# A change to a kernel

A Trainium2 kernel in raw Bass. Each change is traced through the code before it is run; then its result is given, and at the end why.

## The inputs

From the reference program:

~~~python
kernel_name = 'mk_seq_postln_d1_jaxref_r4_944a29'
_drawn_inputs = setup_inputs
def setup_inputs(seed: int=0):
    np.random.seed(seed)
    _w = jnp.asarray
    def _L0_attn_setup():
        import jax, jax.numpy as jnp
        import numpy as np
        BATCH, SEQ, D_MODEL, N_HEADS, D_HEAD = (2, 512, 512, 16, 128)
        ATTN_SCALE = np.sqrt(D_HEAD).astype(np.float32)
        IGNORE = jnp.float32(-100000.0)
        key = jax.random.key(seed)
        ks = jax.random.split(key, 5)
        init = 1.0 / np.sqrt(D_MODEL)
        return {'x': jax.random.normal(ks[0], (BATCH, SEQ, D_MODEL), jnp.float32), 'W_Q': jax.random.normal(ks[1], (N_HEADS, D_MODEL, D_HEAD), jnp.float32) * init, 'W_K': jax.random.normal(ks[2], (N_HEADS, D_MODEL, D_HEAD), jnp.float32) * init, 'W_V': jax.random.normal(ks[3], (N_HEADS, D_MODEL, D_HEAD), jnp.float32) * init, 'W_O': jax.random.normal(ks[4], (N_HEADS, D_HEAD, D_MODEL), jnp.float32) * init, 'b_Q': jnp.zeros((N_HEADS, D_HEAD), jnp.float32), 'b_K': jnp.zeros((N_HEADS, D_HEAD), jnp.float32), 'b_V': jnp.zeros((N_HEADS, D_HEAD), jnp.float32), 'b_O': jnp.zeros((D_MODEL,), jnp.float32)}
    _L0_attn_in = _L0_attn_setup()
    def _L0_ffn_setup():
        import jax, jax.numpy as jnp
        import numpy as np
        D_MODEL = 512
        D_FF = 2048
        def absmean_quant(w):
            scale = jnp.mean(jnp.abs(w))
            mask = (jnp.abs(w) >= scale * 0.7).astype(w.dtype)
            return jnp.sign(w) * mask
        key = jax.random.key(seed)
        k_x, k_w1, k_w2 = jax.random.split(key, 3)
        x = jax.random.normal(k_x, (4, 1024, D_MODEL), dtype=jnp.float32)
        w1 = jax.random.normal(k_w1, (D_FF, D_MODEL), dtype=jnp.float32)
        b1 = jnp.zeros((D_FF,), dtype=jnp.float32)
        w2 = jax.random.normal(k_w2, (D_MODEL, D_FF), dtype=jnp.float32)
        b2 = jnp.zeros((D_MODEL,), dtype=jnp.float32)
        return {'x': x, 'w1': w1, 'b1': b1, 'w2': w2, 'b2': b2}
    _L0_ffn_in = _L0_ffn_setup()
    _d = {'L0_attn_x': _L0_attn_in['x'], 'L0_attn_W_Q': _L0_attn_in['W_Q'], 'L0_attn_W_K': _L0_attn_in['W_K'], 'L0_attn_W_V': _L0_attn_in['W_V'], 'L0_attn_W_O': _L0_attn_in['W_O'], 'L0_attn_b_Q': _L0_attn_in['b_Q'], 'L0_attn_b_K': _L0_attn_in['b_K'], 'L0_attn_b_V': _L0_attn_in['b_V'], 'L0_attn_b_O': _L0_attn_in['b_O'], 'L0_ffn_w1': _L0_ffn_in['w1'], 'L0_ffn_b1': _L0_ffn_in['b1'], 'L0_ffn_w2': _L0_ffn_in['w2'], 'L0_ffn_b2': _L0_ffn_in['b2']}
    _x0 = _d['L0_attn_x']
    _d['L0_attn_x'] = jax.random.normal(jax.random.fold_in(jax.random.key(seed), 1), (1, 2048, 512), dtype=_x0.dtype)
    del _x0
    return _d
def setup_inputs(seed=0):
    import zlib
    import numpy as np
    out = dict(_drawn_inputs(seed))
    spreads = {'L0_attn_b_Q': (0.0, 0.552),
     'L0_attn_b_K': (0.0, 0.8),
     'L0_attn_b_V': (0.0, 0.1),
     'L0_attn_b_O': (0.0, 0.1),
     'L0_ffn_b1': (0.0, 0.8),
     'L0_ffn_b2': (0.0, 0.8)}
    factors = {}
    for name, (base, spread) in spreads.items():
        noise = np.random.default_rng([zlib.crc32(name.encode()), seed]).standard_normal(out[name].shape)
        drawn = base * np.exp(spread * noise) if base else spread * noise
        out[name] = jnp.asarray(drawn.astype(out[name].dtype))
    for name, factor in factors.items():
        out[name] = (out[name] * factor).astype(out[name].dtype)
    return out
~~~

## The kernel

This version passes the check below. Parts that the changes do not touch are left out, as marked.

~~~python
from contextlib import ExitStack
import concourse.bass as bass
from concourse import mybir
F32 = mybir.dt.float32
F32R = mybir.dt.float32r
BF16 = mybir.dt.bfloat16
ALU = mybir.AluOpType
ACT = mybir.ActivationFunctionType
AX_X = mybir.AxisListType.X
P = 128
BANK = 512
EPS = 1e-5
MASKED = -1.0e5
GROUPS = 4
RING = 3
SRING = 4
PTRING = 4
UNITS = 60
HI_UNITS = 56
KTS = 40
EVENTS = 40
CARRY_U = 17
CARRY_K = 16
def event(g, j, b):
    return sum(4 * (n + 1) for n in range(g)) + j * (g + 1) + b
# ... lines 26 to 84 left out
def hi_index(order):
    units = [it[3] if it[0] == "kt" else it[2] for it in order if it[0] in ("q", "k", "vt", "v", "kt")]
    return {u: n for n, u in enumerate(units)}
class Map:
    ZONES = {"x": 64, "w": 18, "even": 24, "k": 16, "v": 16, "odd": 32, "pt": 16, "q": 16, "own": 5}
    def __init__(self, nc):
        self.nc, self.next = nc, {}
        at = -(-nc.sbuf_base // 64) * 64
        for zone, kib in self.ZONES.items():
            self.next[zone] = at
            at += kib * 1024
        self.start = dict(self.next)
        assert at <= nc.sbuf_usable_end
    def stage(self):
        self.next = {z: self.next[z] if z == "own" else a for z, a in self.start.items()}
    def put(self, zone, name, shape, dt=F32):
        size = 2 if dt == BF16 else 4
        for n in shape[1:]:
            size *= n
        t = self.nc.alloc_sbuf_tensor_at(name, shape, dt, offset=self.next[zone])
        self.next[zone] += -(-size // 32) * 32
        return t
def attention_stage(nc, sem, sbuf, banks, ident, H, T, DM, DH, xT, wq, wk, wv, bqkv, f1, f2, abs_sums, z_dram, rinv_dram):
    C = DM // P
    SCALE = float(DH) ** -0.5
    NEG = MASKED / SCALE
    assert DH == P and T == GROUPS * BANK and C == 4
    sb = sbuf.put
    x_hi = sb("x", "x_hi", [P, C, T], F32R)
    x_lo = sb("x", "x_lo", [P, C, T], F32R)
# ... lines 115 to 120 left out
    vt = sb("q", "vt", [P, BANK])
    probs_even = sb("even", "probs_even", [P, GROUPS, 3 * BANK])
    probs_odd = sb("odd", "probs_odd", [P, GROUPS, 4 * BANK])
# ... lines 124 to 127 left out
    w_raw = sb("w", "w_raw", [P, 3, C, DH])
    w_hi = sb("w", "w_hi", [P, 3, C, DH], F32R)
    w_lo = sb("w", "w_lo", [P, 3, C, DH], F32R)
    b_raw = sb("own", "b_raw", [P, 4])
# ... lines 132 to 141 left out
    rinv = sb("own", "rinv", [P, GROUPS])
    probs = [probs_even, probs_odd]
    score, ring, z_ps = banks[0:SRING], banks[SRING:SRING + RING], banks[SRING + RING]
    x_loaded = [sem(f"x_loaded{g}") for g in range(GROUPS)]
    x_hi_ready = sem("x_hi_ready")
    x_lo_ready = sem("x_lo_ready")
    first_w_loaded = sem("first_w_loaded")
    w_loaded = sem("w_loaded")
    w_part = sem("w_part")
    w_ready = sem("w_ready")
    consts = sem("consts")
    ring_full = sem("ring_full")
    ring_hi = sem("ring_hi")
    ring_lo = sem("ring_lo")
# ... lines 156 to 160 left out
    rinv_ready = sem("rinv_ready")
    rinv_saved = sem("rinv_saved")
    rinv_spread = sem("rinv_spread")
    z_stored = [sem(f"z_stored{n}") for n in range(2)]
    f_loaded = sem("f_loaded")
    f_summed = sem("f_summed")
    def load_weights(eng, h, loaded):
        for n, w in enumerate((wq, wk, wv)):
            eng.dma_start(w_raw[:, n, :, :], w[h, :, :].rearrange("(c p) e -> p c e", p=P)
                          ).then_inc(loaded, 16)
        eng.dma_start(b_raw[:, 0:3], bqkv[h, :, :]).then_inc(loaded, 16)
    def count(eng, s, per_head, h, n):
        if isinstance(h, int):
            if h * per_head + n > 0:
                eng.wait_ge(s, h * per_head + n)
        else:
            assert per_head + n > 0
            eng.wait_ge(s, h * per_head + n)
    def bank(first, u):
        return (u if first else u - CARRY_U) % RING
    def slot(first, m):
        return (m if first else m - CARRY_K) % PTRING
    def for_heads(eng, run):
        run(0, head_order(True), True)
        with eng.Fori(1, H) as h:
            run(h, head_order(False), False)
        run(H, tail_order(), False)
    LAST_VT = [it[2] for it in head_order(False) if it[0] == "vt"][-1] - CARRY_U
    last_vt = (H - 1) * UNITS + LAST_VT + 1
    def sync(sp, before_norm, before_tail):
        for g in range(GROUPS):
            blk = slice(g * BANK, (g + 1) * BANK)
            if g == 1:
                sp.wait_ge(first_w_loaded, 64)
            sp.dma_start(probs_odd[:, :, blk], xT.rearrange("(c p) t -> p c t", p=P)[:, :, blk]
                         ).then_inc(x_loaded[g], 16)
        f1_v, f2_v = (f.rearrange("(n p) d -> n p d", p=P) for f in (f1, f2))
        def load_ffn_slices(h):
            for n, f in enumerate((f1_v, f2_v)):
                count(sp, f_summed, 2, h, 0)
                sp.dma_start(f_raw[:, n, :], f[h, :, :]).then_inc(f_loaded, 16)
        def run(h, order, first):
            for it in order:
                if it[0] == "sum":
                    _, gp, carried = it
                    n = gp + 1 - (GROUPS if carried else 0)
                    count(sp, rinv_ready, GROUPS, h, n)
                    sp.dma_start(rinv_dram.rearrange("(p j) -> p j", p=P), rinv[:]).then_inc(rinv_saved, 16)
                    count(sp, rinv_saved, 16 * GROUPS, h, 16 * n)
                    sp.dma_start(rinv_all[:], rinv_dram.rearrange("(a q) -> a q", a=1).to_broadcast([P, BANK])
                                 ).then_inc(rinv_spread, 16)
                if it[0] == "norm":
                    _, gp, u, n = it
                    hz = h - 1 if gp == GROUPS - 1 else h
                    count(sp, ring_lo, UNITS, h, u + 1 - (0 if first else CARRY_U))
                    slot_z = gp % 2
                    sp.dma_start(z_dram[gp, :, :, hz, :].rearrange("i e q -> e i q"),
                                 z_out[:, slot_z, :].rearrange("e (i q) -> e i q", q=P)
                                 ).then_inc(z_stored[slot_z], 16)
        def run_last(h, order, first):
            run(h, order[:-1], first)
            sp.wait_ge(ring_lo, last_vt)
            before_norm(sp)
            run(h, order[-1:], first)
# ... lines 225 to 234 left out
    def gpsimd(pool):
# ... lines 236 to 241 left out
            pool.affine_select(out=m[:], in_=m[:], compare_op=ALU.not_equal, fill=1.0, base=0,
                               pattern=[[-1, P]], channel_multiplier=1).then_inc(consts, 1)
        pool.affine_select(out=mask_bf[:], in_=mask_bf[:], compare_op=ALU.is_ge, fill=NEG, base=0,
                           pattern=[[-1, P]], channel_multiplier=1).then_inc(consts, 1)
        def split(h):
            if isinstance(h, int):
                pool.wait_ge(first_w_loaded, 64)
            else:
                pool.wait_ge(w_loaded, h * 64)
            pool.tensor_tensor(b_cur[:, 0:3], b_raw[:, 0:3], zeros[:, 0:3], ALU.add).then_inc(w_part, 1)
            for n in range(3):
                pool.tensor_scalar(w_hi[:, n, :, :], w_raw[:, n, :, :], 1.0, 0.0, ALU.mult, ALU.add
                                   ).then_inc(w_part, 1)
                pool.wait_ge(w_part, h * 6 + (2 * n + 2))
                last = pool.tensor_tensor(w_lo[:, n, :, :], w_raw[:, n, :, :],
                                          w_hi[:, n, :, :].bitcast(F32), ALU.subtract)
                last.then_inc(w_part if n < 2 else w_ready, 1)
        split(0)
        with pool.Fori(1, H) as h:
            pool.wait_ge(w_part, h * 6)
            pool.wait_ge(w_ready, h)
            load_weights(pool, h, w_loaded)
            pool.wait_ge(ring_lo, (h - 1) * UNITS + (LAST_VT + 1))
            split(h)
    def scalar(act):
        def hi_part(out, src, bias=None):
            if bias is None:
                return nc.scalar.activation(out, src, ACT.Copy)
            return nc.scalar.activation(out, src, ACT.Identity, bias=bias)
        load_weights(act, 0, first_w_loaded)
        def x_part(g):
            blk = slice(g * BANK, (g + 1) * BANK)
            act.wait_ge(x_loaded[g], 16)
            hi_part(x_hi[:, :, blk], probs_odd[:, :, blk]).then_inc(x_hi_ready, 1)
        x_part(0)
        x_part(1)
        def run(h, order, first):
            off = 0 if first else CARRY_U
            for it in order:
                kind, g = it[0], it[1]
                if kind in ("q", "k", "vt", "v"):
                    u = it[2]
                    src = ring[bank(first, u)]
                    count(act, ring_full, UNITS, h, u + 1 - off)
                    if kind == "q":
                        i = hi_part(q_hi[:], src[:], b_cur[:, 0:1])
                    elif kind == "k":
                        i = hi_part(k_hi[:, g * BANK:(g + 1) * BANK], src[:], b_cur[:, 1:2])
                    elif kind == "vt":
                        i = hi_part(vt[:, 0:BANK // 2], src[:, 0:BANK // 2], b_cur[:, 2:3])
                    else:
                        i = hi_part(v_hi[:, g * BANK:(g + 1) * BANK], src[:])
                    i.then_inc(ring_hi, 1)
                    if first and kind == "v" and g == 0:
                        x_part(2)
                        x_part(3)
                elif kind == "kt":
                    _, _, kt, u, m, _ = it
                    c0 = max(0, kt - 4 * g) * P
                    count(act, ring_full, UNITS, h, u + 1 - off)
                    hi_part(pt_hi[:, slot(first, m), c0:], ring[bank(first, u)][:, c0:]
                            ).then_inc(ring_hi, 1)
                elif kind == "exp":
                    _, _, j, b, e = it
                    w = P * (j + 1) if b == g else BANK
                    hh = 4 * g + j + 1 - (16 if e < 0 else 0)
                    count(act, max_ready, 4 * GROUPS, h, hh)
                    nc.scalar.activation(probs[g % 2][:, j, b * BANK:b * BANK + w],
                                         score[e % SRING][:, 0:w], ACT.Exp,
                                         bias=neg_max[:, g % 2, j:j + 1], scale=SCALE,
                                         accum_out=sums[:, g % 2, j, b:b + 1]).then_inc(exp_done, 1)
        for_heads(act, run)
    def vector(dve):
        def x_part(g):
            blk = slice(g * BANK, (g + 1) * BANK)
            dve.wait_ge(x_hi_ready, g + 1)
            dve.tensor_tensor(x_lo[:, :, blk], probs_odd[:, :, blk], x_hi[:, :, blk].bitcast(F32),
                              ALU.subtract).then_inc(x_lo_ready, 1)
        x_part(0)
        x_part(1)
        def run(h, order, first):
            off = 0 if first else CARRY_U
            hi_off = 0 if first else CARRY_K
            hi = hi_index(order)
            for it in order:
                kind, g = it[0], it[1]
                if kind in ("q", "k", "vt", "v"):
# ... lines 329 to 341 left out
                        i = dve.tensor_scalar(vt[:, BANK // 2:], src[:, BANK // 2:], b_cur[:, 2:3], None,
                                              ALU.add)
                    else:
                        i = dve.tensor_tensor(v_lo[:, blk], src[:], v_hi[:, blk].bitcast(F32),
                                              ALU.subtract)
                    i.then_inc(ring_lo, 1)
                    if first and kind == "v" and g == 0:
                        x_part(2)
                        x_part(3)
                elif kind == "kt":
                    _, _, kt, u, m, _ = it
                    c0 = max(0, kt - 4 * g) * P
                    s = slot(first, m)
                    count(dve, ring_hi, HI_UNITS, h, hi[u] + 1 - hi_off)
                    dve.tensor_tensor(pt_lo[:, s, c0:], ring[bank(first, u)][:, c0:],
                                      pt_hi[:, s, c0:].bitcast(F32), ALU.subtract).then_inc(ring_lo, 1)
                elif kind == "norm":
                    _, gp, u, n = it
# ... lines 360 to 364 left out
                    dve.tensor_tensor(z_out[:, gp % 2, :].rearrange("e (j p) -> e j p", p=P),
                                      z_ps[:].rearrange("e (j p) -> e j p", p=P),
                                      rinv_all[:].rearrange("e (p j) -> e j p", p=P), ALU.mult
                                      ).then_inc(ring_lo, 1)
                elif kind == "s":
                    _, _, j, b, e = it
# ... lines 371 to 391 left out
                        else abs_sums[:, n, h:h + 1]
                    dve.tensor_reduce(column, f_raw[:, n, :], AX_X, ALU.add,
                                      apply_absolute_value=True).then_inc(f_summed, 1)
        for_heads(dve, run)
    def tensor(pe, fill):
        pe.wait_ge(consts, 7)
        def project(out, n, g):
            blk = slice(g * BANK, (g + 1) * BANK)
            for c in range(C):
                nc.tensor.matmul(out, w_hi[:, n, c, :], x_hi[:, c, blk], start=(c == 0), stop=False)
                nc.tensor.matmul(out, w_hi[:, n, c, :], x_lo[:, c, blk], start=False, stop=False)
                last = nc.tensor.matmul(out, w_lo[:, n, c, :], x_hi[:, c, blk], start=False,
                                        stop=(c == C - 1))
            return last
        def run(h, order, first):
            off = 0 if first else CARRY_U
            for it in order:
                kind, g = it[0], it[1]
                if kind in ("q", "k", "vt", "v"):
                    u = it[2]
                    out = ring[bank(first, u)]
                    if first and g == 0 and kind != "vt" and kind != "v":
                        pe.wait_ge(w_part, 3 if kind == "q" else 5)
                    if kind == ("vt" if first else "q") and g == 0:
                        pe.wait_ge(w_ready, h + 1)
                    if kind == "q" and first:
                        pe.wait_ge(x_lo_ready, g + 1)
                    count(pe, ring_lo, UNITS, h, u - RING + 1 - off)
                    if kind == "v":
                        u_vt = [x[2] for x in order if x[0] == "vt" and x[1] == g][0]
                        count(pe, ring_lo, UNITS, h, u_vt + 1 - off)
                        for t in range(GROUPS):
                            last = nc.tensor.transpose(out[:, t * P:(t + 1) * P],
                                                       vt[:, t * P:(t + 1) * P], ident[:])
                    else:
                        last = project(out[:], ("q", "k", "vt").index(kind), g)
                    last.then_inc(ring_full, 1)
                elif kind == "kt":
                    _, _, kt, u, m, carried = it
                    count(pe, ring_lo, UNITS, h, u - RING + 1 - off)
                    count(pe, exp_done, EVENTS, h, event(g, 3, kt // 4) + 1 + carried)
                    for j in range(max(0, kt - 4 * g), GROUPS):
                        last = nc.tensor.transpose(ring[bank(first, u)][:, j * P:(j + 1) * P],
                                                   probs[g % 2][:, j, kt * P:(kt + 1) * P], ident[:])
                    last.then_inc(ring_full, 1)
                elif kind == "fill":
                    fill(pe)
                elif kind == "pv":
# ... lines 440 to 448 left out
                    if end:
                        last.then_inc(ring_full, 1)
                elif kind == "s":
                    _, _, j, b, e = it
# ... lines 453 to 463 left out
                    if b == g:
                        last = nc.tensor.matmul(out[:, w - P:w], ident_bf[:], mask_bf[:], start=False,
                                                stop=True)
                    last.then_inc(score_full, 1)
        for_heads(pe, run)
    return dict(
# ... lines 470 to 473 left out
def post_norm(nc, dve, var, r0, t1, t2, rstd, chain, base, root, root_ready, turn):
    dve.wait_ge(root_ready, turn)
    dve.reciprocal(r0, root).then_inc(chain, 1)
    dve.wait_ge(chain, base + 1)
    dve.tensor_tensor(t1, r0, r0, ALU.mult).then_inc(chain, 1)
    dve.wait_ge(chain, base + 2)
    dve.tensor_tensor(t2, t1, var, ALU.mult).then_inc(chain, 1)
    dve.wait_ge(chain, base + 3)
    dve.tensor_scalar(t1, t2, -0.5, 1.5, ALU.mult, ALU.add).then_inc(chain, 1)
    dve.wait_ge(chain, base + 4)
    dve.tensor_tensor(rstd, t1, r0, ALU.mult).then_inc(chain, 1)
    dve.wait_ge(chain, base + 5)
def projection_stage(nc, sem, sbuf, banks, before, H, T, DM, F, x, wo, bo, w1T, w2T, abs_sums, w1_t, w2_t, z_dram,
                     x1_dram):
    TILES = T // P
    PAIRS = TILES // 2
    HALF = F * (DM // P) // PAIRS
    WO_PARTS = 8
    HP = H // WO_PARTS
    FILL = H // 4
# ... lines 494 to 497 left out
    zt_raw = sb("w", "zt_raw", [P, H, P])
    zt_hi = [None, None]
    zt_lo = [None, None]
    zt_hi[0] = sb("even", "zt_hi0", [P, H, P], F32R)
    zt_lo[0] = sb("even", "zt_lo0", [P, H, P], F32R)
    zt_hi[1] = sb("even", "zt_hi1", [P, H, P], F32R)
    zt_lo[1] = sb("k", "zt_lo1", [P, H, P], F32R)
# ... lines 505 to 526 left out
    z_loaded = sem("z_loaded")
    z_hi_ready = sem("z_hi_ready")
    z_lo_ready = sem("z_lo_ready")
# ... lines 530 to 553 left out
    w2_flat = w2_t[:].rearrange("p c d -> p (c d)")
    def after(eng, s, value, least):
        if least > 0:
            eng.wait_ge(s, value)
    def for_pairs(eng, pair, before_last=None):
        pair(0, 0)
        with eng.Fori(1, PAIRS - 1) as it:
            pair(it, 1)
        pair(PAIRS - 1, PAIRS - 1, before_last)
    def load_z(sp, i, least):
        after(sp, z_lo_ready, i, least)
        sp.dma_start(zt_raw[:], z_dram.rearrange("g i e h q -> (g i) e h q")[i, :, :, :]
                     ).then_inc(z_loaded, 16)
    def first_loads(sp):
        for n in range(WO_PARTS):
            if n >= 2:
                sp.wait_ge(wo_lo_ready, n - 1)
            sp.dma_start(wo_raw[:, n % 2, :, :], wo_v[:, n * HP:(n + 1) * HP, :]
                         ).then_inc(wo_loaded[n % 2], 16)
            if n == 1:
                sp.wait_ge(*before["group_stored"](0))
                load_z(sp, 0, 0)
    def second_loads(sp):
        sp.dma_start(bo_all[:], bo.rearrange("(a d) -> a d", a=1).to_broadcast([P, DM])
                     ).then_inc(bo_loaded, 16)
        load_z(sp, 1, 1)
    def sync(sp, before_last):
        sp.wait_ge(before["ring_lo"], before["all_heads_units"])
        sp.wait_ge(before["f_summed"], 2 * H)
        def pair(it, least, before_last=None):
            for p in range(2):
                if p == 1 and before_last:
                    before_last()
                i = it * 2 + p
                if isinstance(it, int) and i == 1:
                    for s in before["z_stored"]:
                        sp.wait_ge(s, before["stores"])
                if not (isinstance(it, int) and i in (0, TILES - 1)):
                    load_z(sp, i + 1, 2 * least + p + 1)
                after(sp, xb_ready, i - 1, 2 * least + p - 1)
                sp.dma_start(x_t[:, p, :], x_v[i, :, :]).then_inc(x_loaded[p], 16)
                after(sp, ternary, i, 2 * least + p)
                if p == 0:
                    sp.dma_start(f_raw[:], w1T[it, :, :]).then_inc(f_loaded, 16)
                else:
                    sp.dma_start(f_raw[:].rearrange("p (a d) -> p a d", d=DM), w2_v[it, :, :, :]
                                 ).then_inc(f_loaded, 16)
        for_pairs(sp, pair, before_last)
    def gpsimd(pool):
        def split(hi, lo, raw, hi_ready, lo_ready, count):
            pool.tensor_scalar(hi, raw, 1.0, 0.0, ALU.mult, ALU.add).then_inc(hi_ready, 1)
            pool.wait_ge(hi_ready, count)
            pool.tensor_tensor(lo, raw, hi.bitcast(F32), ALU.subtract).then_inc(lo_ready, 1)
        pool.wait_ge(before["ring_lo"], before["last_vt"])
        for n in range(WO_PARTS):
            pool.wait_ge(wo_loaded[n % 2], 16 * (n // 2 + 1))
            hs = slice(n * HP, (n + 1) * HP)
            split(wo_hi[:, hs, :], wo_lo[:, hs, :], wo_raw[:, n % 2, :, :], wo_hi_ready, wo_lo_ready, n + 1)
        pool.wait_ge(before["ring_lo"], before["all_heads_units"])
        pool.wait_ge(z_loaded, 16)
        split(zt_hi[0][:], zt_lo[0][:], zt_raw[:], z_hi_ready, z_lo_ready, 1)
        pool.wait_ge(bo_loaded, 16)
        def pair(it, least, before_last=None):
            for p in range(2):
                if p == 1 and before_last:
                    before_last()
                i = it * 2 + p
                pool.wait_ge(x_loaded[p], it * 16 + 16)
                after(pool, r_ready, i - 1, 2 * least + p - 1)
                pool.tensor_tensor(xb_t[:, p, :], x_t[:, p, :], bo_all[:], ALU.add).then_inc(xb_ready, 1)
                pool.wait_ge(x1_ready, i + 1)
                pool.dma_start(x1_v[i, :, :], x1_t[:, p, :]).then_inc(x1_stored[p], 16)
        for_pairs(pool, pair)
    def root_of(act, i):
        act.wait_ge(var_ready, i + 1)
        nc.scalar.activation(root, var, ACT.Sqrt).then_inc(root_ready, 1)
    def scalar(act, before_last):
        def z_part(i, p):
            act.wait_ge(z_loaded, i * 16 + 16)
            nc.scalar.activation(zt_hi[p][:], zt_raw[:], ACT.Copy).then_inc(z_hi_ready, 1)
        def pair(it, least, before_last=None):
            for p in range(2):
                if p == 1 and before_last:
                    before_last()
                i = it * 2 + p
                if not (isinstance(it, int) and i == TILES - 1):
                    after(act, out_full, i, 2 * least + p)
                    z_part(i + 1, 1 - p)
                if not (isinstance(it, int) and i == TILES - 1):
                    root_of(act, i)
        for_pairs(act, pair, before_last)
    def finish(dve, it, p, least):
        i = it * 2 + p
        post_norm(nc, dve, var, r0, t1, t2, rstd, ln_chain, i * 5, root, root_ready, i + 1)
        after(dve, x1_stored[p], it * 16, least)
        dve.tensor_scalar(x1_t[:, p, :], r_t[:], mv[:, 0, 0:1], rstd, ALU.subtract, ALU.mult
                          ).then_inc(x1_ready, 1)
    def vector(dve, before_last):
        def z_part(i, p):
            dve.wait_ge(z_hi_ready, i + 1)
            dve.tensor_tensor(zt_lo[p][:], zt_raw[:], zt_hi[p][:].bitcast(F32), ALU.subtract
                              ).then_inc(z_lo_ready, 1)
        def thresholds():
            dve.wait_ge(total_ready, 1)
            dve.tensor_scalar(thr[:], sum_ps, 1.0 / (F * DM), 0.7, ALU.mult, ALU.mult).then_inc(scale_ready, 1)
            dve.wait_ge(scale_ready, 1)
            dve.tensor_scalar(neg_thr[:], thr[:], -1.0, None, ALU.mult).then_inc(thr_ready, 1)
            dve.wait_ge(thr_ready, 1)
        dve.memset(ones[:], 1.0).then_inc(ones_ready, 1)
        dve.tensor_reduce(sums[:], abs_sums[:], AX_X, ALU.add).then_inc(sums_ready, 1)
        def pair(it, least, before_last=None):
            for p in range(2):
                if p == 1 and before_last:
                    before_last()
                i = it * 2 + p
                if not (isinstance(it, int) and i == TILES - 1):
                    z_part(i + 1, 1 - p)
                if isinstance(it, int) and i == 0:
                    thresholds()
                dve.wait_ge(out_full, i + 1)
                dve.wait_ge(xb_ready, i + 1)
                after(dve, x1_ready, i, 2 * least + p)
                dve.tensor_tensor(r_t[:], out_ps[p][:], xb_t[:, p, :], ALU.add).then_inc(r_ready, 1)
                dve.wait_ge(r_ready, i + 1)
                dve.bn_stats(st[:], r_t[:]).then_inc(ln_step, 1)
                dve.wait_ge(f_loaded, i * 16 + 16)
                dve.tensor_scalar(below[:], f_raw[:], neg_thr[:, p:p + 1], None, ALU.is_le
                                  ).then_inc(below_ready, 1)
                dve.wait_ge(ln_step, i * 2 + 1)
                dve.wait_ge(below_ready, i + 1)
                flat = (w1_flat, w2_flat)[p]
                dve.scalar_tensor_tensor(out=flat[:, bass.ds(it * HALF, HALF)], in0=f_raw[:],
                                         scalar=thr[:, p:p + 1], in1=below[:], op0=ALU.is_ge,
                                         op1=ALU.subtract).then_inc(ternary, 1)
                dve.bn_aggr(mv[:, 0, :], st[:]).then_inc(ln_step, 1)
                dve.wait_ge(ln_step, i * 2 + 2)
                dve.tensor_scalar(var, mv[:, :, 1], EPS, None, ALU.add).then_inc(var_ready, 1)
                if not (isinstance(it, int) and i == TILES - 1):
                    finish(dve, it, p, least)
        for_pairs(dve, pair, before_last)
    def tile_heads(pe, it, p, heads):
        for h in heads:
            if isinstance(it, int) and it == 0 and p == 0 and h % HP == 0:
                pe.wait_ge(wo_lo_ready, h // HP + 1)
            if isinstance(it, int) and it == 0 and p == 0 and h == 0:
                pe.wait_ge(z_lo_ready, 1)
            a_hi, a_lo = zt_hi[p][:, h, :], zt_lo[p][:, h, :]
            nc.tensor.matmul(out_ps[p][:], a_hi, wo_hi[:, h, :], start=(h == 0), stop=False)
            nc.tensor.matmul(out_ps[p][:], a_hi, wo_lo[:, h, :], start=False, stop=False)
            last = nc.tensor.matmul(out_ps[p][:], a_lo, wo_hi[:, h, :], start=False, stop=(h == H - 1))
            if h == H - 1:
                last.then_inc(out_full, 1)
    def tensor(pe, before_last):
        def pair(it, least, before_last=None):
            for p in range(2):
                if p == 1 and before_last:
                    before_last()
                i = it * 2 + p
                if isinstance(it, int) and i == 0:
                    tile_heads(pe, it, p, range(FILL, H))
                    pe.wait_ge(ones_ready, 1)
                    pe.wait_ge(sums_ready, 1)
                    nc.tensor.matmul(sum_ps, ones[:], sums[:], start=True, stop=True).then_inc(total_ready, 1)
                else:
                    pe.wait_ge(z_lo_ready, i + 1)
                    after(pe, r_ready, i - 1, 2 * least + p - 1)
                    tile_heads(pe, it, p, range(H))
        for_pairs(pe, pair, before_last)
# ... lines 722 to 726 left out
def ffn_stage(nc, sem, sbuf, banks, ident, b2_all, before, T, DM, F, w1_t, w2_t, b1T, b2, x1_dram, out):
    C = DM // P
    FT = F // P
    LAG = 3
    HRING = 4
# ... lines 732 to 769 left out
    def after(eng, s, value, least):
        if least > 0:
            eng.wait_ge(s, value)
    def for_groups(eng, group):
        group(0, 0)
        with eng.Fori(1, GROUPS - 1) as g:
            group(g, 1)
        group(GROUPS - 1, GROUPS - 1)
    def load_first(sp):
        for s in before["x1_stored"]:
            sp.wait_ge(s, 16 * GROUPS // 2)
        sp.dma_start(x1[:], x1_v[0, :, :, :]).then_inc(x1_loaded, 16)
    def sync(sp):
# ... lines 783 to 785 left out
        for s in before["x1_stored"]:
            sp.wait_ge(s, 16 * before["pairs"])
        def group(g, least):
            if not (isinstance(g, int) and g == GROUPS - 1):
                sp.wait_ge(t_lo, g * C + C)
                sp.wait_ge(x1b_ready, g * GROUPS + GROUPS)
                sp.dma_start(x1[:], x1_v[g + 1, :, :, :]).then_inc(x1_loaded, 16)
            for i in range(GROUPS):
                sp.wait_ge(y_ready, g * GROUPS + (i + 1))
                sp.dma_start(out_v[g, :, i, :], y_t[:, i, :]).then_inc(y_stored, 16)
        for_groups(sp, group)
        sp.wait_ge(y_stored, 16 * GROUPS * GROUPS)
    def gpsimd(pool):
        pool.wait_ge(before["out_full"], before["tiles"])
        pool.wait_ge(bias_loaded, 32)
        def group(g, least):
            pool.wait_ge(x1_loaded, g * 16 + 16)
            after(pool, r_ready, g * GROUPS, least)
            for i in range(GROUPS):
                last = pool.tensor_tensor(x1b[:, i, :], x1[:, i, :], b2_all[:], ALU.add)
                last.then_inc(x1b_ready, 1)
        for_groups(pool, group)
    def transposed_hi(act, g):
        for c in range(C):
            act.wait_ge(t_full, g * C + (c + 1))
            nc.scalar.activation(xt_hi[:, c, :], tp[c][:], ACT.Copy).then_inc(t_hi, 1)
    def scalar(act):
        act.wait_ge(bias_loaded, 32)
        def root_of(turn, least):
            if least > 0:
                act.wait_ge(var_ready, turn)
                nc.scalar.activation(root, var, ACT.Sqrt).then_inc(root_ready, 1)
        def group(g, least):
            for f in range(FT):
                if f == LAG:
                    if isinstance(g, int) and g == 0:
                        before["last_root"](act)
                    root_of(g, least)
                act.wait_ge(up_full, g * FT + (f + 1))
                after(act, h_lo_ready, g * FT + (f - 1), least * FT + f - 1)
                nc.scalar.activation(g_t[:, f % 2, :], up[f % 2][:], ACT.Gelu, bias=b1_all[:, f:f + 1]
                                     ).then_inc(gelu_done, 1)
            if not (isinstance(g, int) and g == GROUPS - 1):
                transposed_hi(act, g + 1)
        for_groups(act, group)
        root_of(GROUPS, GROUPS)
    def transposed_lo(dve, g):
        for c in range(C):
            dve.wait_ge(t_hi, g * C + (c + 1))
            dve.tensor_tensor(xt_lo[:, c, :], tp[c][:], xt_hi[:, c, :].bitcast(F32), ALU.subtract
                              ).then_inc(t_lo, 1)
    def vector(dve):
        def finish(turn, least):
            if least > 0:
                post_norm(nc, dve, var, r0, t1, t2, rstd, ln_chain, turn * 5 - 5, root, root_ready, turn)
                for i in range(GROUPS):
                    dve.tensor_scalar(y_t[:, i, :], r_t[:, i, :], mv[:, i, 0:1], rstd[:, i:i + 1], ALU.subtract,
                                      ALU.mult).then_inc(y_ready, 1)
        def group(g, least):
            for f in range(FT):
                if f == LAG:
                    if isinstance(g, int) and g == 0:
                        before["last_finish"](dve)
                    finish(g, least)
                dve.wait_ge(gelu_done, g * FT + (f + 1))
                dve.tensor_copy(h_hi[:, f % HRING, :], g_t[:, f % 2, :]).then_inc(h_hi_ready, 1)
                dve.wait_ge(h_hi_ready, g * FT + (f + 1))
                dve.tensor_tensor(h_lo[:, f % HRING, :], g_t[:, f % 2, :],
                                  h_hi[:, f % HRING, :].bitcast(F32), ALU.subtract).then_inc(h_lo_ready, 1)
            if not (isinstance(g, int) and g == GROUPS - 1):
                transposed_lo(dve, g + 1)
            dve.wait_ge(x1b_ready, g * GROUPS + GROUPS)
            after(dve, y_ready, g * GROUPS, least)
            after(dve, y_stored, g * 16 * GROUPS, least)
            for i in range(GROUPS):
                dve.wait_ge(acc_full, g * GROUPS + (i + 1))
                dve.tensor_tensor(r_t[:, i, :], acc[i][:], x1b[:, i, :], ALU.add).then_inc(r_ready, 1)
                dve.wait_ge(r_ready, g * GROUPS + (i + 1))
                dve.bn_stats(st[:, i, :], r_t[:, i, :]).then_inc(stats_ready, 1)
            dve.wait_ge(stats_ready, g * GROUPS + GROUPS)
            dve.memset(small[:, 6, :], 0.0)
            for i in range(GROUPS):
                dve.bn_aggr(mv[:, i, :], st[:, i, :]).then_inc(aggr_ready, 1)
            dve.wait_ge(aggr_ready, g * GROUPS + GROUPS)
            dve.tensor_scalar(var, mv[:, :, 1], EPS, None, ALU.add).then_inc(var_ready, 1)
        for_groups(dve, group)
        finish(GROUPS, GROUPS)
    def transpose_group(pe, g, least):
        pe.wait_ge(x1_loaded, g * 16 + 16)
        for c in range(C):
            if c >= 2:
                after(pe, gelu_done, g * FT + (c - 3), (least - 1) * FT + 1)
            for i in range(GROUPS):
                last = nc.tensor.transpose(tp[c][:, i * P:(i + 1) * P],
                                           x1[:, i, c * P:(c + 1) * P], ident[:])
            last.then_inc(t_full, 1)
    def tensor(pe):
        def first_product(g, f, least):
            after(pe, gelu_done, g * FT + (f - 1), least * FT + f - 1)
            for c in range(C):
                w = w1_t[:, c, f * P:(f + 1) * P]
                nc.tensor.matmul(up[f % 2][:], w, xt_hi[:, c, :], start=(c == 0), stop=False)
                last = nc.tensor.matmul(up[f % 2][:], w, xt_lo[:, c, :], start=False, stop=(c == C - 1))
            last.then_inc(up_full, 1)
        def second_product(g, f, least, tiles=range(GROUPS)):
            pe.wait_ge(h_lo_ready, g * FT + (f + 1))
            for i in tiles:
                if isinstance(g, int) and g == 0 and f == 0 and i == 0:
                    pe.wait_ge(before["ternary"], before["tiles"])
                    pe.wait_ge(before["r_ready"], before["tiles"])
                if f == 0:
                    after(pe, r_ready, g * GROUPS + (i + 1 - GROUPS), (least - 1) * GROUPS + i + 1)
                tok = slice(i * P, (i + 1) * P)
                nc.tensor.matmul(acc[i][:], h_hi[:, f % HRING, tok], w2_t[:, f, :], start=(f == 0), stop=False)
                last = nc.tensor.matmul(acc[i][:], h_lo[:, f % HRING, tok], w2_t[:, f, :], start=False,
                                        stop=(f == FT - 1))
                if f == FT - 1:
                    last.then_inc(acc_full, 1)
        def group(g, least):
            if isinstance(g, int) and g == 0:
                pe.wait_ge(before["ternary"], before["tiles"] - 1)
            pe.wait_ge(t_lo, g * C + C)
            for f in range(FT):
                first_product(g, f, least)
                if f >= LAG:
                    second_product(g, f - LAG, least)
            if not (isinstance(g, int) and g == GROUPS - 1):
                transpose_group(pe, g + 1, least + 1)
            if isinstance(g, int) and g == GROUPS - 1:
                second_product(g, FT - LAG, least)
                for i in range(GROUPS):
                    for f in range(FT - LAG + 1, FT):
                        second_product(g, f, least, (i,))
            else:
                for f in range(FT - LAG, FT):
                    second_product(g, f, least)
        for_groups(pe, group)
    return dict(
        sync=sync, gpsimd=gpsimd, scalar=scalar, vector=vector, tensor=tensor, load_first=load_first,
        transpose_group=transpose_group, transposed_hi=transposed_hi, transposed_lo=transposed_lo)
def layer(nc, a, out):
    T, DM = a["x"].shape
    H, _, DH = a["wq"].shape
    F = a["b1T"].shape[0] * a["b1T"].shape[1]
    z_dram = nc.dram_tensor("z_scratch", (GROUPS, GROUPS, DH, H, P), F32, kind="Internal").ap()
    rinv_dram = nc.dram_tensor("rinv_scratch", (BANK,), F32, kind="Internal").ap()
    x1_dram = nc.dram_tensor("x1_scratch", (T, DM), F32, kind="Internal").ap()
    with ExitStack() as ctx:
        def sem(name):
            return ctx.enter_context(nc.semaphore(name))
        banks = [ctx.enter_context(nc.psum_tensor(f"bank{n}", [P, BANK], F32)) for n in range(8)]
# ... lines 937 to 949 left out
        with nc.Block() as block:
            @block.sync
            def _(sp):
                attention["sync"](sp, projection["first_loads"], projection["second_loads"])
                projection["sync"](sp, lambda: ffn["load_first"](sp))
                ffn["sync"](sp)
            @block.gpsimd
            def _(pool):
                attention["gpsimd"](pool)
                projection["gpsimd"](pool)
                ffn["gpsimd"](pool)
            @block.scalar
            def _(act):
                attention["scalar"](act)
                projection["scalar"](act, lambda: ffn["transposed_hi"](act, 0))
                ffn["scalar"](act)
            @block.vector
            def _(dve):
                attention["vector"](dve)
                projection["vector"](dve, lambda: ffn["transposed_lo"](dve, 0))
                ffn["vector"](dve)
            @block.tensor
            def _(pe):
                attention["tensor"](pe, projection["first_heads"])
                projection["tensor"](pe, lambda: ffn["transpose_group"](pe, 0, 0))
                ffn["tensor"](pe)
def kernel(**inputs):
# ... lines 977 to 979 left out
    def get(name):
        return np.asarray(inputs["L0_" + name])
    x = get("attn_x")[0]
    w1, w2 = get("ffn_w1"), get("ffn_w2")
    F, DM = w1.shape
# ... lines 985 to 993 left out
    aps = {n: nc.dram_tensor("in_" + n, v.shape, mybir.dt.from_np(v.dtype), kind="ExternalInput").ap()
           for n, v in arrays.items()}
    out = nc.dram_tensor("out", x.shape, F32, kind="ExternalOutput").ap()
# ... lines 997 to 1000 left out
~~~

## The check

Each version is built for the chip and then run in the instruction-level simulator with its race detector on. The run must end, and the outputs must be finite and agree with the reference within bounds. A version can fail by a data race, a semaphore race, a deadlock, NaN or inf, wrong values, a read of memory that it has not written, or a refusal by the build. The simulator fills memory that was never written with NaN and refuses most reads of bytes that still belong to an earlier tile.

## Change 1, to the kernel above

~~~diff
--- before.py
+++ after.py
@@ -145,7 +145,9 @@
     x_loaded = [sem(f"x_loaded{g}") for g in range(GROUPS)]
     x_hi_ready = sem("x_hi_ready")
     x_lo_ready = sem("x_lo_ready")
-    first_w_loaded = sem("first_w_loaded")
+    first_q_loaded = sem("first_q_loaded")
+    first_kv_loaded = sem("first_kv_loaded")
+    first_q_split = sem("first_q_split")
     w_loaded = sem("w_loaded")
     w_part = sem("w_part")
     w_ready = sem("w_ready")
@@ -164,11 +166,12 @@
     z_stored = [sem(f"z_stored{n}") for n in range(2)]
     f_loaded = sem("f_loaded")
     f_summed = sem("f_summed")
-    def load_weights(eng, h, loaded):
-        for n, w in enumerate((wq, wk, wv)):
+    def load_weights(eng, h, q_loaded, kv_loaded):
+        eng.dma_start(w_raw[:, 0, :, :], wq[h, :, :].rearrange("(c p) e -> p c e", p=P)).then_inc(q_loaded, 16)
+        eng.dma_start(b_raw[:, 0:3], bqkv[h, :, :]).then_inc(q_loaded, 16)
+        for n, w in ((1, wk), (2, wv)):
             eng.dma_start(w_raw[:, n, :, :], w[h, :, :].rearrange("(c p) e -> p c e", p=P)
-                          ).then_inc(loaded, 16)
-        eng.dma_start(b_raw[:, 0:3], bqkv[h, :, :]).then_inc(loaded, 16)
+                          ).then_inc(kv_loaded, 16)
     def count(eng, s, per_head, h, n):
         if isinstance(h, int):
             if h * per_head + n > 0:
@@ -191,7 +194,7 @@
         for g in range(GROUPS):
             blk = slice(g * BANK, (g + 1) * BANK)
             if g == 1:
-                sp.wait_ge(first_w_loaded, 64)
+                sp.wait_ge(first_kv_loaded, 32)
             sp.dma_start(probs_odd[:, :, blk], xT.rearrange("(c p) t -> p c t", p=P)[:, :, blk]
                          ).then_inc(x_loaded[g], 16)
         f1_v, f2_v = (f.rearrange("(n p) d -> n p d", p=P) for f in (f1, f2))
@@ -245,22 +248,24 @@
                            pattern=[[-1, P]], channel_multiplier=1).then_inc(consts, 1)
         def split(h):
             if isinstance(h, int):
-                pool.wait_ge(first_w_loaded, 64)
+                pool.wait_ge(first_q_loaded, 32)
             else:
                 pool.wait_ge(w_loaded, h * 64)
             pool.tensor_tensor(b_cur[:, 0:3], b_raw[:, 0:3], zeros[:, 0:3], ALU.add).then_inc(w_part, 1)
-            for n in range(3):
+            if isinstance(h, int):
+                pool.wait_ge(first_kv_loaded, 32)
+            for n in range(1 if isinstance(h, int) else 0, 3):
                 pool.tensor_scalar(w_hi[:, n, :, :], w_raw[:, n, :, :], 1.0, 0.0, ALU.mult, ALU.add
                                    ).then_inc(w_part, 1)
-                pool.wait_ge(w_part, h * 6 + (2 * n + 2))
+                pool.wait_ge(w_part, h * 6 + 2 * n if not isinstance(h, int) else 2 * n)
                 last = pool.tensor_tensor(w_lo[:, n, :, :], w_raw[:, n, :, :],
                                           w_hi[:, n, :, :].bitcast(F32), ALU.subtract)
                 last.then_inc(w_part if n < 2 else w_ready, 1)
         split(0)
         with pool.Fori(1, H) as h:
-            pool.wait_ge(w_part, h * 6)
+            pool.wait_ge(w_part, h * 6 - 2)
             pool.wait_ge(w_ready, h)
-            load_weights(pool, h, w_loaded)
+            load_weights(pool, h, w_loaded, w_loaded)
             pool.wait_ge(ring_lo, (h - 1) * UNITS + (LAST_VT + 1))
             split(h)
     def scalar(act):
@@ -268,13 +273,13 @@
             if bias is None:
                 return nc.scalar.activation(out, src, ACT.Copy)
             return nc.scalar.activation(out, src, ACT.Identity, bias=bias)
-        load_weights(act, 0, first_w_loaded)
-        def x_part(g):
+        load_weights(act, 0, first_q_loaded, first_kv_loaded)
+        def x_part(g, cs=slice(0, C)):
             blk = slice(g * BANK, (g + 1) * BANK)
             act.wait_ge(x_loaded[g], 16)
-            hi_part(x_hi[:, :, blk], probs_odd[:, :, blk]).then_inc(x_hi_ready, 1)
-        x_part(0)
-        x_part(1)
+            hi_part(x_hi[:, cs, blk], probs_odd[:, cs, blk]).then_inc(x_hi_ready, 1)
+        for c in (0, 2):
+            x_part(0, slice(c, c + 2))
         def run(h, order, first):
             off = 0 if first else CARRY_U
             for it in order:
@@ -292,6 +297,8 @@
                     else:
                         i = hi_part(v_hi[:, g * BANK:(g + 1) * BANK], src[:])
                     i.then_inc(ring_hi, 1)
+                    if first and kind == "k" and g == 0:
+                        x_part(1)
                     if first and kind == "v" and g == 0:
                         x_part(2)
                         x_part(3)
@@ -312,13 +319,18 @@
                                          accum_out=sums[:, g % 2, j, b:b + 1]).then_inc(exp_done, 1)
         for_heads(act, run)
     def vector(dve):
-        def x_part(g):
+        def x_part(g, cs=slice(0, C)):
             blk = slice(g * BANK, (g + 1) * BANK)
-            dve.wait_ge(x_hi_ready, g + 1)
-            dve.tensor_tensor(x_lo[:, :, blk], probs_odd[:, :, blk], x_hi[:, :, blk].bitcast(F32),
+            dve.wait_ge(x_hi_ready, g + 2 if g else cs.start // 2 + 1)
+            dve.tensor_tensor(x_lo[:, cs, blk], probs_odd[:, cs, blk], x_hi[:, cs, blk].bitcast(F32),
                               ALU.subtract).then_inc(x_lo_ready, 1)
-        x_part(0)
-        x_part(1)
+        dve.wait_ge(first_q_loaded, 32)
+        dve.tensor_copy(w_hi[:, 0, :, :], w_raw[:, 0, :, :]).then_inc(first_q_split, 1)
+        dve.wait_ge(first_q_split, 1)
+        dve.tensor_tensor(w_lo[:, 0, :, :], w_raw[:, 0, :, :], w_hi[:, 0, :, :].bitcast(F32), ALU.subtract
+                          ).then_inc(first_q_split, 1)
+        for c in (0, 2):
+            x_part(0, slice(c, c + 2))
         def run(h, order, first):
             off = 0 if first else CARRY_U
             hi_off = 0 if first else CARRY_K
@@ -345,6 +357,8 @@
                         i = dve.tensor_tensor(v_lo[:, blk], src[:], v_hi[:, blk].bitcast(F32),
                                               ALU.subtract)
                     i.then_inc(ring_lo, 1)
+                    if first and kind == "k" and g == 0:
+                        x_part(1)
                     if first and kind == "v" and g == 0:
                         x_part(2)
                         x_part(3)
@@ -395,9 +409,11 @@
         for_heads(dve, run)
     def tensor(pe, fill):
         pe.wait_ge(consts, 7)
-        def project(out, n, g):
+        def project(out, n, g, in_halves):
             blk = slice(g * BANK, (g + 1) * BANK)
             for c in range(C):
+                if in_halves and c == 2:
+                    pe.wait_ge(x_lo_ready, 2)
                 nc.tensor.matmul(out, w_hi[:, n, c, :], x_hi[:, c, blk], start=(c == 0), stop=False)
                 nc.tensor.matmul(out, w_hi[:, n, c, :], x_lo[:, c, blk], start=False, stop=False)
                 last = nc.tensor.matmul(out, w_lo[:, n, c, :], x_hi[:, c, blk], start=False,
@@ -411,11 +427,13 @@
                     u = it[2]
                     out = ring[bank(first, u)]
                     if first and g == 0 and kind != "vt" and kind != "v":
-                        pe.wait_ge(w_part, 3 if kind == "q" else 5)
+                        pe.wait_ge(w_part, 1 if kind == "q" else 3)
+                    if first and g == 0 and kind == "q":
+                        pe.wait_ge(first_q_split, 2)
                     if kind == ("vt" if first else "q") and g == 0:
                         pe.wait_ge(w_ready, h + 1)
                     if kind == "q" and first:
-                        pe.wait_ge(x_lo_ready, g + 1)
+                        pe.wait_ge(x_lo_ready, g + 2 if g else 1)
                     count(pe, ring_lo, UNITS, h, u - RING + 1 - off)
                     if kind == "v":
                         u_vt = [x[2] for x in order if x[0] == "vt" and x[1] == g][0]
@@ -424,7 +442,7 @@
                             last = nc.tensor.transpose(out[:, t * P:(t + 1) * P],
                                                        vt[:, t * P:(t + 1) * P], ident[:])
                     else:
-                        last = project(out[:], ("q", "k", "vt").index(kind), g)
+                        last = project(out[:], ("q", "k", "vt").index(kind), g, first and g == 0 and kind == "q")
                     last.then_inc(ring_full, 1)
                 elif kind == "kt":
                     _, _, kt, u, m, carried = it
@@ -606,12 +624,13 @@
             pool.tensor_tensor(lo, raw, hi.bitcast(F32), ALU.subtract).then_inc(lo_ready, 1)
         pool.wait_ge(before["ring_lo"], before["last_vt"])
         for n in range(WO_PARTS):
+            if n == WO_PARTS - 2:
+                pool.wait_ge(before["ring_lo"], before["all_heads_units"])
+                pool.wait_ge(z_loaded, 16)
+                split(zt_hi[0][:], zt_lo[0][:], zt_raw[:], z_hi_ready, z_lo_ready, 1)
             pool.wait_ge(wo_loaded[n % 2], 16 * (n // 2 + 1))
             hs = slice(n * HP, (n + 1) * HP)
             split(wo_hi[:, hs, :], wo_lo[:, hs, :], wo_raw[:, n % 2, :, :], wo_hi_ready, wo_lo_ready, n + 1)
-        pool.wait_ge(before["ring_lo"], before["all_heads_units"])
-        pool.wait_ge(z_loaded, 16)
-        split(zt_hi[0][:], zt_lo[0][:], zt_raw[:], z_hi_ready, z_lo_ready, 1)
         pool.wait_ge(bo_loaded, 16)
         def pair(it, least, before_last=None):
             for p in range(2):
@@ -912,10 +931,9 @@
             if not (isinstance(g, int) and g == GROUPS - 1):
                 transpose_group(pe, g + 1, least + 1)
             if isinstance(g, int) and g == GROUPS - 1:
-                second_product(g, FT - LAG, least)
-                for i in range(GROUPS):
-                    for f in range(FT - LAG + 1, FT):
-                        second_product(g, f, least, (i,))
+                for i, lags in ((0, (3, 2)), (1, (3, 2)), (0, (1,)), (1, (1,)), (2, (3, 2, 1)), (3, (3, 2, 1))):
+                    for lag in lags:
+                        second_product(g, FT - lag, least, (i,))
             else:
                 for f in range(FT - LAG, FT):
                     second_product(g, f, least)
~~~

### Trace

1. The hunks, in order.
 - Semaphores: `first_w_loaded` becomes `first_q_loaded`, `first_kv_loaded` and `first_q_split`.
 - `load_weights`: W_Q and the biases count on one semaphore, W_K and W_V on another.
 - `sync`: SP waits for `first_kv_loaded` 32.
 - `split`: for head 0 Pool drops n = 0. The `w_part` counts and the guard before the next load change.
 - `scalar`/`vector`: x block 0 is done in two halves of c, and block 1 moves after the k item of group 0. DVE splits `w_raw[:, 0]` into `w_hi[:, 0]` and `w_lo[:, 0]`.
 - `tensor`: new wait values and a wait at c == 2 in `project`.
 - Projection Pool: the z split moves before wo part 6.
 - FFN: the last group's `second_product` order changes.

2. Load counts. For head 0, `first_q_loaded` gets 16 + 16 = 32 and `first_kv_loaded` gets 32. The waits ask for exactly 32 each, the full total, so no partial count can pass. For later heads both arguments are `w_loaded`: 4 × 16 = 64 per head, and `pool.wait_ge(w_loaded, h * 64)` matches. Of the x blocks, SP's wait holds back only 1 to 3.

3. `w_part` on Pool. In head 0 b_cur gives 1 and w_hi[1] gives 2; the wait is 2n = 2. Then w_lo[1] gives 3 and w_hi[2] gives 4; the wait is 4. w_lo[2] goes to `w_ready`, so head 0 ends at 4. For h = 1: b_cur 5, w_hi[0] 6, wait 6 + 0 = 6; w_lo[0] 7, w_hi[1] 8, wait 8; w_lo[1] 9, w_hi[2] 10, wait 10. It ends at 10 = 6·2 − 2. For h = 15 it starts at 88 and the first inner wait is 90, after b_cur 89 and w_hi[0] 90. `h * 6 - 2` in the loop gives 4 at h = 1. The conditional expression binds as (h*6 + 2n) or 2n. The counts are exact.

4. PE's waits in head 0. For q: `w_part` 1 means b_cur is written, and `first_q_split` 2 means both DVE writes are done, the copy being waited for before the subtract. For k: `w_part` 3 means b_cur, w_hi[1] and w_lo[1]. For vt: `w_ready` 1, which follows w_hi[2] through Pool's wait for 4. ACT's use of b_cur as a bias follows PE's `ring_full`. Every weight read in head 0 has its writer ordered.

5. x halves. ACT raises `x_hi_ready` to 1 and 2 for block 0, then 3, 4 and 5. DVE waits for `cs.start // 2 + 1` = 1, 2, and then `g + 2` = 3, 4, 5. PE waits for `x_lo_ready` 1 before c = 0, 2 before c = 2, and 3 for q of group 1. Could moving block 1 behind the k item close a cycle? Of the x blocks, k of group 0 needs only block 0. Block 1's load needs only `first_kv_loaded`. DVE's block 1 part needs only ACT's third increment, and ACT issues it after its own k item. The item order comes from `head_order`, which is left out; the counts close for a group's q before its k.

6. The new DVE instructions on w. `dve.tensor_copy(w_hi[:, 0, :, :], w_raw[:, 0, :, :])` writes an F32R SBUF tile from fp32, as DVE does for `h_hi`, so it is a legal form. The subtract reads `w_raw[:, 0]` again. Its write follows the load through `first_q_loaded` 32.

7. Who overwrites `w_raw[:, 0]` next? Pool does, at h = 1, with `load_weights(pool, h, w_loaded, w_loaded)`, whose first DMA writes `w_raw[:, 0, :, :]`. Its guards are `pool.wait_ge(w_part, h * 6 - 2)`, which is 4, and `pool.wait_ge(w_ready, h)`, which is 1. By step 3, all four `w_part` increments and the `w_ready` increment come from Pool's own instructions.

8. Is DVE's read ordered some other way? Before the loop Pool waits on `first_q_loaded` and `first_kv_loaded`, both raised by DMAs that ACT issued, neither following DVE. `first_q_split` is waited on by DVE and PE only. Pool's wait on `ring_lo`, which would imply that DVE is past its split, comes after `load_weights`. The left-out gpsimd lines stand before `split(0)` and the DVE split comes after `first_q_loaded`; nothing printed joins them. In the old code Pool itself read all three slots, and its `w_part`/`w_ready` waits covered those reads; with n = 0 moved to DVE that cover is gone. The overview page of the Trainium skill states that engines run in parallel and synchronize only through semaphores. So DVE's two reads of `w_raw[:, 0]` and the head 1 DMA write are unordered.

9. Does timing hide it? Pool runs five instructions and waits for W_K and W_V first, while DVE runs two short ones, so the bytes would probably come out right. That is no ordering: a detector that follows waits sees a write after read with none. `w_hi[:, 0]`, by contrast, is rewritten by Pool only after `ring_lo` reaches LAST_VT + 1, which follows PE's and DVE's uses. `b_raw` is still read by Pool and covered by `w_part`.

10. The z split. SP's part n needs `wo_lo_ready` n − 1, so part 7 needs 6, given by parts 0 to 5 before Pool's new wait. SP can therefore leave `first_loads`, z is loaded at n = 1, and DVE's last norm does not depend on SP's last store. The `all_heads_units` wait still precedes the write of `zt_hi[0]` over the "even" zone. `z_hi_ready` 1 and `z_lo_ready` 1 are unchanged. No cycle shows.

11. FFN tail. For i = 0 and 1, lags 3 and 2, then lag 1; for i = 2 and 3, all three. Each acc[i] sees f = 13, 14, 15 once, in order. f == 15 occurs for i = 0, 1, 2, 3, so `acc_full` counts match DVE's `i + 1`. Each product waits for `h_lo_ready` f + 1, and slots 1, 2, 3 of HRING are not rewritten in the last group. This closes.

12. Weighing: counts, halves, the z move and the tail order hold. One fault remains, present on every schedule as a missing edge: the head 1 weight DMA into `w_raw[:, 0]` against DVE's head 0 split. The forecast is a data race report; the doubt is only that the reads finish long before the DMA in time.

Verdict before the run: it fails with a data race (chance of passing: 14 in 100).

### Result

The version failed with a data race.

~~~text
RaceCondition: Single-core race (core 0)
WRITE(w_raw_66) without proper synchronization with prior op READ(w_raw_66) which is DVE instruction #2, but this WRITE is only synchronized with DVE instructions through #0. The current op is SDMA packets on SWDGE queue 0 (qPoolDynamic) engines 0,1,2,3,4,5,6,7,8,9,10,11,12,13,14,15 (#0 on engine 0).
Prior Instruction I-1465 : DVE TensorTensor wait:S[first_q_split]>=1 out=[dt.float32r@w_lo_68_set:[[1536, 128], [1, 512]]] in=[dt.float32@w_raw_66_set:[[1536, 128], [1, 512]], dt.float32@w_hi_67_set:[[1536, 128], [1, 512]]] op=AluOpType.subtract  update:S[first_q_split]++1
Current Instruction I-474 :  PL DMACopy out=[dt.float32@w_raw_66_set:[[1536, 128], [128, 4], [1, 128]], R64[Pool_bcreg0_lo:Pool_bcreg0_hi]] in=[dt.float32@in_wq_set:R[Pool_tmp_472][[128, 128], [16384, 4], [1, 128]], R64[Pool_bcreg0_lo:Pool_bcreg0_hi]] queue=qPoolDynamic mode=Copy oob_is_err=True cce_op=AluOpType.bypass single_packet=False ant_dge_precooked=False  update:S[w_loaded]+=16
~~~

## Trying a fix

Steps 7 and 8 found it: the write into w_raw_66 is Pool's head 1 W_Q load on qPoolDynamic, and the read is DVE instruction #2, the subtract that raises first_q_split. The write knows DVE only through #0. Pool needs a wait for first_q_split 2 before that load.

~~~diff
--- before.py
+++ after.py
@@ -263,4 +263,5 @@
                 last.then_inc(w_part if n < 2 else w_ready, 1)
         split(0)
+        pool.wait_ge(first_q_split, 2)
         with pool.Fori(1, H) as h:
             pool.wait_ge(w_part, h * 6 - 2)
~~~

Count 2 arrives with the subtract, and DVE issues that only after the copy's count 1, so both reads of w_raw slot 0 precede every load in the loop. The semaphore is raised nowhere else and stays at 2. No cycle arises: DVE's split needs only the loads that ACT issues. The remaining risk is a second fault hidden by this early one, in the left-out item order, the moved z split or the FFN tail; those counts close on paper. Chance of passing: 87 in 100.

The patched version passed the check.

The run confirms that the wait removes the reported race and that the check finds no second fault behind it; the patched version was not run on a chip. The patch cures the fault and keeps the whole change. It gives up an overlap: all four head 1 loads now wait for DVE's split, though only the W_Q load writes the bytes that DVE reads. The wait could also stand in the loop, directly before `load_weights`.

## Why change 1 failed

The rule that decides the case is that of the Trainium skill's overview: engines run in parallel and synchronize only through semaphores. In the passing kernel Pool itself read all three slots, and `pool.wait_ge(w_part, h * 6)` with `w_ready` covered those reads. A chip has the same missing order; whether the DMA ever overtakes the short DVE reads is not run.

The trace in hindsight. The forecast was right, and by the reported pair: steps 7 and 8 decided it. Step 5 rested on the left-out `head_order` for a group's q before its k; the patched version ran to its end, so no cycle closes there. It also keeps the counts, the x halves, the moved z split and the FFN tail of steps 2 to 6, 10 and 11, and passed with them together; no run tested one of them alone. Step 9's doubt, whether timing would hide the race, is settled for the checker only.

To carry over. When a read of a reloaded buffer moves from the engine that issues the reload to another engine, check that the reload's guards are ordered after the new reader's reads, through a semaphore that it raises or through a chain of waits that starts from one; counts that still balance on the old engine do not cover it.
